# A change to a kernel

A Trainium2 kernel in raw Bass. Each change is traced through the code before it is run; then its result is given, and at the end why.

## The inputs

From the reference program:

~~~python
kernel_name = 'mk_adj_preln_d2_adj_r2_b1ede9'
_drawn_inputs = setup_inputs
def setup_inputs(seed: int=0):
    np.random.seed(seed)
    _w = jnp.asarray
    def _rec_inputs():
        import jax
        import jax.numpy as jnp
        _gk = jax.random.key(seed)
        x = -0.000929 + 1 * jax.random.normal(jax.random.fold_in(_gk, 1), (4096, 128), jnp.float32)
        _a = jax.random.bernoulli(jax.random.fold_in(_gk, 2), 0.00390625, (4096, 4096))
        adj = _a.astype(jnp.int32)
        return (x, adj)
    x, adj = _rec_inputs()
    def _L0_gnn_setup():
        import jax, jax.numpy as jnp
        import numpy as np
        from jax import lax
        N = 4096
        D = 128
        CHUNK = 128
        key = jax.random.key(seed)
        k1, k2 = jax.random.split(key)
        x = jax.random.normal(k1, (N, D), dtype=jnp.float32)
        adj = jax.random.randint(k2, (N, N), 0, 2, dtype=jnp.int32)
        return {'x': x, 'adj': adj}
    _L0_gnn_all = _L0_gnn_setup()
    _L0_gnn_in = {k: v for k, v in _L0_gnn_all.items() if k in ()}
    del _L0_gnn_all
    def _L1_gnn_setup():
        import jax, jax.numpy as jnp
        import numpy as np
        N = 4096
        IN_F = 128
        OUT_F = 128
        ALPHA = 0.2
        NEG_FILL = -9000000000000000.0
        key = jax.random.key(seed)
        k_adj, k_h, k_w, k_a = jax.random.split(key, 4)
        adj = jax.random.randint(k_adj, (N, N), 0, 2, dtype=jnp.int32)
        h = jax.random.normal(k_h, (N, IN_F), dtype=jnp.float32)
        W = jax.random.normal(k_w, (IN_F, OUT_F), dtype=jnp.float32) * (2.0 / (IN_F + OUT_F)) ** 0.5
        a = jax.random.normal(k_a, (2 * OUT_F, 1), dtype=jnp.float32) * (2.0 / (2 * OUT_F + 1)) ** 0.5
        return {'adj': adj, 'h': h, 'W': W, 'a': a}
    _L1_gnn_all = _L1_gnn_setup()
    _L1_gnn_in = {k: v for k, v in _L1_gnn_all.items() if k in ('W', 'a')}
    del _L1_gnn_all
    return {'x': x, 'adj': adj, 'L1_gnn_W': _L1_gnn_in['W'], 'L1_gnn_a': _L1_gnn_in['a']}
def setup_inputs(seed=0):
    import zlib
    import numpy as np
    out = dict(_drawn_inputs(seed))
    spreads = {}
    factors = {}
    for name, (base, spread) in spreads.items():
        noise = np.random.default_rng([zlib.crc32(name.encode()), seed]).standard_normal(out[name].shape)
        drawn = base * np.exp(spread * noise) if base else spread * noise
        out[name] = jnp.asarray(drawn.astype(out[name].dtype))
    for name, factor in factors.items():
        out[name] = (out[name] * factor).astype(out[name].dtype)
    return out
~~~

## The kernel

This version passes the check below. Parts that the changes do not touch are left out, as marked.

~~~python
from contextlib import ExitStack
import concourse.bass as bass
from concourse import mybir
from concourse.alu_op_type import AluOpType as ALU
F32 = mybir.dt.float32
BF16 = mybir.dt.bfloat16
FP8 = mybir.dt.float8e4
I32 = mybir.dt.int32
U32 = mybir.dt.uint32
ACT = mybir.ActivationFunctionType
X = mybir.AxisListType.X
P = 128
TOP = 8
SLOTS = 40
SURE = 8
GR = 4
EPS = 1e-5
# ... lines 18 to 21 left out
LEAST_DEN = 1e-18
MOST_DEN = 1e30
def gnn_layers(nc, x, adj, W, a, out):
    N, D = x.shape
    T = N // P
    NG = T // GR
    GP = GR * P
    CAND = T * TOP
    KC = 512 // P
    NK = T // KC
    TB = 1024 // P
    NT = T // TB
    D1 = D + 1
    XC = 4
    XT = T // XC
    AHEAD = GR * NG
    LUMP = (NG + 1) // 2
    ctx = ExitStack()
    with ctx:
        def sb(name, shape, dt=F32):
            return ctx.enter_context(nc.sbuf_tensor(name, shape, dt))
        def ps(name, shape, dt=F32):
            return ctx.enter_context(nc.psum_tensor(name, shape, dt))
        def sem(name):
            return ctx.enter_context(nc.semaphore(name))
        h_rows = nc.dram_tensor("h_rows", [N, D], F32, kind="Internal").ap()
        maskT_rows = nc.dram_tensor("maskT_rows", [T, P, T, P], FP8, kind="Internal").ap()
        adj_t = sb("adj_t", [P, 2, N], I32)
        x_sb = sb("x_sb", [P, T, D])
        G = sb("G", [P, 2, SLOTS, D])
        attended = sb("attended", [P, T, D1])
        Whg = sb("Whg", [P, T, D1])
        r_all = sb("r_all", [P, N])
        blocks = sb("blocks", [P, GR * GP + 2 * LUMP * GR * GP // 4])
        masks = sb("masks", [P, N])
        weights = blocks[:, 0:GR * GP].rearrange("p (j i) -> p j i", j=GR)
        M = blocks[:, GR * GP:].bitcast(FP8).rearrange("p (b n i q) -> p b n i q", b=2, n=LUMP, i=GR)
        h_sb = blocks[:, 0:N].rearrange("p (t d) -> p t d", t=T)
        sign = masks[:, 0:N // 2].bitcast(BF16)
# ... lines 61 to 82 stand in the diff
        h2 = sb("h2", [P, GR, D])
        h2T_g = sb("h2T_g", [P, GP])
        WhT_g = sb("WhT_g", [P, GP])
        lam = sb("lam", [P, T])
        g_col = sb("g_col", [P, T])
# ... lines 88 to 93 stand in the diff
        a_sb = sb("a_sb", [D, 2])
        a1_all = sb("a1_all", [D, P])
        a2_all = sb("a2_all", [D, P])
        Wa = sb("Wa", [D, 2])
# ... lines 98 to 103 left out
        rden = sb("rden", [P, T])
# ... lines 105 to 116 left out
        p_key = [ps(f"p_key{i}", [P, 512]) for i in range(2)]
        p_att = [ps(f"p_att{i}", [P, 512]) for i in range(2)]
        p_grp = ps("p_grp", [P, 512])
        p_small = ps("p_small", [P, 512])
        x_in = [sem(f"x_in{c}") for c in range(XC)]
        w_in = sem("w_in")
        consts = sem("consts")
# ... lines 124 to 131 left out
        var_ready = sem("var_ready")
        std_ready = sem("std_ready")
        h_ready = sem("h_ready")
# ... lines 135 to 137 left out
        T_ready = sem("T_ready")
        T_copied = sem("T_copied")
        mask_stored = [sem(f"mask_stored{b}") for b in range(2)]
# ... lines 141 to 146 stand in the diff
        zeroed = sem("zeroed")
        turn = sem("turn")
        gathered = [sem(f"gathered{b}") for b in range(2)]
        reduced = sem("reduced")
        shift_ready = sem("shift_ready")
        h2_ready = sem("h2_ready")
        grp_mm = sem("grp_mm")
        grp_copied = sem("grp_copied")
        M_in = [sem(f"M_in{b}") for b in range(2)]
        w_ready = sem("w_ready")
        w_used = sem("w_used")
        att_added = sem("att_added")
        norm_done = sem("norm_done")
# ... lines 160 to 171 left out
        var2_ready = sem("var2_ready")
        std2_ready = sem("std2_ready")
# ... lines 174 to 196 left out
        def lump(g, q):
            if q == 0:
                return 0, (g + 1) // 2, g * g, (g * g + 1) // 2
            if q == 1:
                return (g + 1) // 2, g // 2 + 1, g * g + (g + 1) // 2, ((g + 1) * (g + 1) + 1) // 2
# ... lines 202 to 218 stand in the diff
            with eng.Fori(1, NG - 1) as g:
                for q in range(GR):
                    step(g, q)
        def in_range(t):
            return t if isinstance(t, int) else nc.s_assert_within(
# ... lines 224 to 239 left out
        def _(sp):
# ... lines 241 to 246 left out
            for b in range(2):
                sp.dma_start(adj_t[:, b], adj_tiles[b]).then_inc(adj_in[b], 16)
            for c in range(XC):
                sp.wait_ge(h_ready, c + 1)
                sp.dma_start(rows(h_rows)[:, c * XT:(c + 1) * XT], h_sb[:, c * XT:(c + 1) * XT]).then_inc(h_stored, 16)
            def load_adj(t, q):
                sp.wait_ge(sign_ready, t + 1)
                sp.dma_start(adj_t[:, q % 2], adj_tiles[in_range(t + 2)]).then_inc(adj_in[q % 2], 16)
            def store_mask(t, q):
                sp.wait_ge(T_copied, NT * (t + 1))
                sp.dma_start(maskT_rows[t], maskT[:, q % 2]).then_inc(mask_stored[q % 2], 16)
            def load_lump(g, q):
                if q == 0:
                    for k in range(2):
                        sp.wait_ge(mask_stored[k], 16 * (GR // 2) * (g + 1))
                if isinstance(g, int) and lump(g, q)[1] == 0:
                    return
                b = q % 2
                def one(d, n, k):
                    I, J = group_of(g, q, d)
                    sp.dma_start(M[:, b, k] if isinstance(k, int) else M[:, b, bass.ds(k, 1)].rearrange("p n i q -> p (n i) q"),
                                 maskT_rows.rearrange("(I i) p (J j) r -> I J p i (j r)", i=GR, j=GR)[I, J])\
# ... lines 269 to 282 stand in the diff
                store_mask(q, q)
            over_groups(sp, step)
# ... lines 285 to 290 stand in the diff
                    store_out(g, g % 2)
            for b in range(2):
                sp.wait_ge(out_stored[b], 16 * NG // 2)
            sp.wait_ge(redo_known, 1)
            with sp.If(sp.value_load(redo[0:1, 0:1], min_val=0, max_val=1)):
                for c in range(XC):
                    sp.dma_start(x_sb[:, c * XT:(c + 1) * XT], rows(x)[:, c * XT:(c + 1) * XT]).then_inc(x_again, 16)
# ... lines 298 to 308 left out
                with sp.Fori(1, T // 2) as i:
                    for b in range(2):
                        sp.wait_ge(adj2_used, 2 * i + b - 1)
                        sp.dma_start(adj_t[:, b], adj_tiles[2 * i + b]).then_inc(adj2_in[b], 16)
                        sp.wait_ge(res_ready, 2 * i + b - 1)
                        sp.dma_start(out_tiles[2 * i + b - 2], res[:, b]).then_inc(stored[b], 16)
                for b in range(2):
                    sp.wait_ge(res_ready, T - 1 + b)
                    sp.dma_start(out_tiles[T - 2 + b], res[:, b]).then_inc(stored[b], 16)
                for b in range(2):
                    sp.wait_ge(stored[b], 16 * (T // 2))
# ... lines 320 to 326 stand in the diff
            pool.wait_ge(consts, 3)
# ... lines 328 to 333 stand in the diff
                    G[:, b, k, :], None, h_rows, bass.IndirectOffsetOnAxis(ap=idx[:, b, k:k + 1], axis=0),
                    bounds_check=N - 1, oob_is_err=False).then_inc(gathered[b], 16)
            def gather_while(b, k, n):
                with pool.If(n > k):
# ... lines 338 to 350 left out
        def _(act):
            act.wait_ge(WT_ready, 1)
            act.activation(WT_sb[:], p_grp[:, 0:D], ACT.Copy).then_inc(WT_copied, 1)
# ... lines 354 to 361 stand in the diff
                    act.wait_ge(T_ready, NT * t)
                act.activation(sign, adj_t[:, b], ACT.Sign, accum_out=sign_sum[:, b:b + 1]).then_inc(sign_ready, 1)
                if not (isinstance(t, int) and t < 2):
# ... lines 365 to 386 stand in the diff
                act.activation(WhT_g[:], p_grp[:], ACT.Copy).then_inc(grp_copied, 1)
                act.wait_ge(grp_mm, 4 * g + 3)
# ... lines 389 to 395 stand in the diff
                    act.activation(Whg[:, t, 0:D].rearrange("p t d -> p (t d)"), p_grp[:, q * P:(q + 1) * P], ACT.Copy,
                                   scale=g_col[:, t])
                act.activation(Whg[:, tiles, D:D1].rearrange("p t o -> p (t o)"), g_col[:, tiles], ACT.Copy).then_inc(grp_copied, 1)
            mask(0, 0, 0)
            act.memzero(attended[:]).then_inc(norm_done, 1)
# ... lines 401 to 404 left out
            act.wait_ge(lists_ready, 1)
            for q in range(2, GR):
                mask(q, q % 2, q // 2)
                zero(q, q % 2)
            def step(g, q):
                t = GR * (g + 1) + q
# ... lines 411 to 418 stand in the diff
                act.activation(elu_e(g % 2), elu_neg(g % 2), ACT.Exp).then_inc(elu_exp, 1)
            act.wait_ge(redo_known, 1)
            with act.If(act.value_load(redo[0:1, 0:1], min_val=0, max_val=1)):
                act.wait_ge(var2_ready, 1)
                act.activation(rstd[:], rstd[:], ACT.Sqrt).then_inc(std2_ready, 1)
# ... lines 424 to 434 left out
                with act.Fori(0, T // 2) as i:
                    for b in range(2):
                        t = 2 * i + b
                        act.wait_ge(z_ready, t + 1)
                        act.activation(G0, G0, ACT.Exp, bias=neg_max[:, b:b + 1], accum_out=den[:, b:b + 1]).then_inc(e_ready, 1)
                        for g in range(T // 4):
                            act.wait_ge(eT_ready, t * (T // 4) + g + 1)
                            act.activation(h_sb[:, 4 * g:4 * g + 4, :], p_key[g % 2][:], ACT.Copy).then_inc(eT_copied, 1)
                        act.wait_ge(hm_ready, t + 1)
# ... lines 444 to 450 stand in the diff
            pe.matmul(p_small[:, 0:2], WT_sb[:], a_sb[:], start=True, stop=True).then_inc(Wa_ready, 1)
            pe.wait_ge(Wa_sq, 1)
            pe.matmul(p_small[:, 0:2], ones[:], Wa[:], start=True, stop=True).then_inc(norm_ready, 1)
            pe.wait_ge(bound_ready, 1)
            def transposes(t):
                pe.wait_ge(sign_ready, t + 1)
                for k in range(NT):
                    if not (isinstance(t, int) and NT * t + k < 2):
                        pe.wait_ge(T_copied, NT * t + k - 1)
                    for s in range(TB):
                        j = k * TB + s
                        last = pe.transpose(p_T[k % 2][:, s * P:(s + 1) * P], sign[:, j * P:(j + 1) * P], ident_b[:])
                    last.then_inc(T_ready, 1)
            def keys(t, b):
                for c in range(NK):
# ... lines 466 to 474 stand in the diff
                pe.matmul(p_small[0:1, 0:P], degree[:], ident[:], start=True, stop=True).then_inc(degT_ready, 1)
            def group(g):
                pe.wait_ge(h2_ready, g + 1)
                if not (isinstance(g, int) and g == 0):
                    pe.wait_ge(grp_copied, 4 * g)
                for q in range(GR):
                    last = pe.transpose(p_grp[:, q * P:(q + 1) * P], h2[:, q, :], ident[:])
                last.then_inc(grp_mm, 1)
                pe.wait_ge(grp_copied, 4 * g + 1)
                pe.matmul(p_grp[:], W_sb[:], h2T_g[:], start=True, stop=True).then_inc(grp_mm, 1)
                pe.wait_ge(grp_copied, 4 * g + 2)
                for q in range(GR):
                    pe.matmul(p_small[:, P + q:P + q + 1], WhT_g[:, q * P:(q + 1) * P], a_sb[:, 1:2], start=True, stop=True)
                pe.matmul(p_grp[:], a1_all[:], WhT_g[:], start=True, stop=True).then_inc(grp_mm, 1)
                pe.wait_ge(grp_copied, 4 * g + 3)
# ... lines 490 to 496 stand in the diff
                    for j in range(GR):
                        pe.wait_ge(w_ready, AHEAD + GR * n + j + 1)
                        for i in range(GR):
                            last = pe.matmul(p_att[i // 2][:, i % 2 * D1:(i % 2 + 1) * D1], weights[:, j, i * P:(i + 1) * P],
                                             Whg[:, bass.ds(GR * J + j, 1), :].rearrange("p t d -> p (t d)"),
# ... lines 502 to 509 stand in the diff
                transposes(q + 1)
# ... lines 511 to 531 stand in the diff
            pe.matmul(p_small[0:1, 0:1], lost_row[:, 0:1], ones[:, 0:1], start=True, stop=True).then_inc(lost_sum, 1)
            pe.wait_ge(redo_known, 1)
            with pe.If(pe.value_load(redo[0:1, 0:1], min_val=0, max_val=1)):
                pe.wait_ge(h2_all, 1)
                for g in range(T // 4):
                    if g >= 2:
                        pe.wait_ge(hT_copied, g - 1)
                    for q in range(4):
                        last = pe.transpose(p_key[g % 2][:, q * P:(q + 1) * P], h_sb[:, 4 * g + q, :], ident[:])
                    last.then_inc(hT_ready, 1)
                for g in range(T // 4):
# ... lines 543 to 548 left out
                    for q in range(4):
                        last = pe.matmul(p_att[1][:, q * P:(q + 1) * P], h2T[:, (4 * g + q) * P:(4 * g + q + 1) * P], W_sb[:],
# ... lines 551 to 554 left out
                    for q in range(4):
                        last = pe.matmul(p_small[:, 8 + q:9 + q], WhT[:, (4 * g + q) * P:(4 * g + q + 1) * P], a_sb[:, 0:1],
                                         start=True, stop=True)
                    last.then_inc(W_mm, 1)
                def attend_row(t, b, first):
                    pe.wait_ge(e_ready, t + 1)
                    for g in range(T // 4):
# ... lines 562 to 565 left out
                        for q in range(4):
                            last = pe.transpose(p_key[g % 2][:, q * P:(q + 1) * P], G0[:, 4 * g + q, :], ident[:])
# ... lines 568 to 570 left out
                    for g in range(T // 4):
                        pe.wait_ge(eT_copied, t * (T // 4) + g + 1)
                        for q in range(4):
                            j = 4 * g + q
                            last = pe.matmul(p_att[b][:, 0:D], h_sb[:, j, :], Wh[:, j, :], start=(j == 0), stop=(j == T - 1))
# ... lines 576 to 582 left out
        def _(dve):
            V = nc.vector
            def then(ins):
                dve.drain()
                return ins
# ... lines 588 to 594 stand in the diff
            dve.wait_ge(w_in, 48)
            dve.wait_ge(consts, 1)
            V.tensor_scalar(a1_all[:], ones[:], a_sb[:, 0:1], None, ALU.mult)
            V.tensor_scalar(a2_all[:], ones[:], a_sb[:, 1:2], None, ALU.mult).then_inc(a_ready, 1)
            dve.wait_ge(Wa_ready, 1)
            then(V.tensor_copy(bound[:], p_small[:, 0:2]))
            V.tensor_tensor(Wa[:], bound[:], bound[:], ALU.mult).then_inc(Wa_sq, 1)
            dve.wait_ge(bound_ready, 1)
# ... lines 603 to 629 stand in the diff
                    for s in range(KC):
# ... lines 631 to 711 stand in the diff
                then(V.reciprocal(rden[:, tiles], attended[:, tiles, D:D1].rearrange("p t o -> p (t o)")))
                if I >= 2:
                    dve.wait_ge(out_stored[b], 16 * (I // 2))
                then(V.tensor_tensor(elu_pos(b), attended[:, tiles, 0:D], rden[:, tiles].unsqueeze(2).to_broadcast([P, GR, D]), ALU.mult))
                V.tensor_scalar(elu_neg(b), elu_pos(b), 0.0, None, ALU.min).then_inc(elu_in, 1)
                then(V.scalar_tensor_tensor(elu_pos(b), elu_pos(b), 0.0, x_sb[:, tiles, :], ALU.max, ALU.add))
            def finish(I):
                b = I % 2
                dve.wait_ge(elu_exp, I + 1)
                V.scalar_tensor_tensor(elu_out(b), elu_e(b), -1.0, elu_pos(b), ALU.add, ALU.add).then_inc(out_ready, 1)
            def after(I):
                if I < NG - 1:
                    divide(I)
                if 0 < I:
                    finish(I - 1)
            attend(NG - 1, 0, after)
            attend(NG - 1, 1, after)
            attend(NG - 1, 2)
            attend(NG - 1, 3)
            divide(NG - 1)
            dens = attended[:, :, D:D1].rearrange("p t o -> p (t o)")
            V.tensor_scalar(rden[:], dens, LEAST_DEN, None, ALU.is_ge)
            V.tensor_scalar(lam[:], dens, MOST_DEN, None, ALU.is_le)
            dve.drain()
            then(V.tensor_tensor(rden[:], rden[:], lam[:], ALU.mult))
            then(V.tensor_reduce(lost_row[:, 1:2], rden[:], axis=X, op=ALU.add))
# ... lines 738 to 744 left out
            with dve.If(dve.value_load(redo[0:1, 0:1], min_val=0, max_val=1)):
                dve.sem_inc(back_tile, 1)
                dve.sem_inc(back_used, 2)
                with dve.Fori(0, T) as t:
# ... lines 749 to 753 left out
                    with dve.Fori(0, CH // 2) as c:
                        for b in range(2):
                            dve.wait_ge(back_h[b], t * (16 * CH // 2) + 16 * c + 16)
                            for r in range(T):
                                j = (2 * c + b) * T + r
                                then(V.scalar_tensor_tensor(acc, G[:, b, r, :], key[:, bass.ds(j, 1)], acc, ALU.mult, ALU.max))
# ... lines 760 to 768 stand in the diff
                dve.drain()
                V.tensor_scalar(h_sb, h_sb, 0.0, None, ALU.max).then_inc(h2_all, 1)
                dve.wait_ge(W_copied, T)
                def attend_row(i, b, first):
# ... lines 773 to 815 left out
~~~

## The check

Each version is built for the chip and then run in the instruction-level simulator with its race detector on. The run must end, and the outputs must be finite and agree with the reference within bounds. A version can fail by a data race, a semaphore race, a deadlock, NaN or inf, wrong values, a read of memory that it has not written, or a refusal by the build. The simulator fills memory that was never written with NaN and refuses most reads of bytes that still belong to an earlier tile.

## Change 1, to the kernel above

~~~diff
--- before.py
+++ after.py
@@ -61,22 +61,20 @@
         maskT = masks[:, N // 2:].bitcast(FP8).rearrange("p (b t i) -> p b t i", b=2, t=T)
         assert GR * GP * 4 + 2 * LUMP * GR * GP <= blocks[:].free_nbytes()
         cand = sb("cand", [P, CAND])
-        cand_up = sb("cand_up", [P, CAND])
-        seg_base = sb("seg_base", [P, CAND])
         nbrs = sb("nbrs", [P, SLOTS])
         idx = sb("idx", [P, 2, SLOTS], U32)
         junk = sb("junk", [P, SLOTS])
         degree = sb("degree", [P, 1])
         sign_sum = sb("sign_sum", [P, 2])
-        lost = sb("lost", [P, 3, T])
+        lost = sb("lost", [P, 2, T])
         lost_row = sb("lost_row", [P, 2])
         n_slots = sb("n_slots", [1, 2], I32)
-        landed = sb("landed", [1, 2])
         landed_i = sb("landed_i", [1, 2], I32)
         deg_max = sb("deg_max", [1, 1])
+        deg_junk = sb("deg_junk", [1, P])
         redo = sb("redo", [1, 1], I32)
         nbr_row = sb("nbr_row", [P, D])
-        stats = sb("stats", [P, 2, 6])
+        stats = sb("stats", [P, XT, 6])
         mv = sb("mv", [P, T, 2])
         rstd = sb("rstd", [P, T])
         shift = sb("shift", [P, T])
@@ -88,6 +86,7 @@
         ident = sb("ident", [P, P])
         ident_b = sb("ident_b", [P, P], BF16)
         down_b = sb("down_b", [P, P], BF16)
+        seg_b = sb("seg_b", [P, T, P], BF16)
         ones = sb("ones", [P, P])
         W_sb = sb("W_sb", [D, D])
         WT_sb = sb("WT_sb", [D, D])
@@ -141,6 +140,8 @@
         key_ready = sem("key_ready")
         key_used = sem("key_used")
         passed = sem("passed")
+        act_passed = sem("act_passed")
+        pe_passed = sem("pe_passed")
         deg_ready = sem("deg_ready")
         degT_ready = sem("degT_ready")
         lists_ready = sem("lists_ready")
@@ -202,17 +203,27 @@
             if q == 2:
                 return 0, g // 2, g * g + g + 1, (g * g + g) // 2
             return g // 2, (g + 1) // 2, g * g + g + 1 + g // 2, ((g + 1) * (g + 2)) // 2
+        def due(g, q):
+            if q == GR - 1:
+                return g, 0
+            return None if isinstance(g, int) and g == 0 else (g - 1, q + 1)
         def group_of(g, q, d):
             return (d, g) if q < 2 else (g, d)
-        def blocks_of(eng, g, q, body, straight=False):
-            lo, n, number, _ = lump(g, q)
-            if isinstance(g, int) and (straight or n < 2):
-                for k in range(n):
-                    body(lo + k, number + k, k)
+        def part(eng, g, q, lo, hi, body):
+            first, n, number, _ = lump(g, q)
+            if isinstance(g, int):
+                for k in range(lo, min(hi, n)):
+                    body(first + k, number + k, k)
                 return
-            guard = ExitStack() if isinstance(g, int) else eng.If(n > 0)
-            with guard, eng.Fori(0, n) as k:
-                body(lo + k, number + k, k)
+            most = lump(NG - 2 if q == 0 else NG - 3, q)[1]
+            if lo >= most:
+                return
+            if hi - lo == 1:
+                with eng.If(n > lo):
+                    body(first + lo, number + lo, lo)
+            else:
+                with eng.If(n > lo), eng.Fori(lo, n) as k:
+                    body(first + k, number + k, k)
         def over_groups(eng, step):
             for q in range(GR):
                 step(0, q)
@@ -269,14 +280,15 @@
                         .then_inc(M_in[b], 16)
                 read = ((g * (2 * g - 1) + 1) // 2, g * g, g * g + (g + 1) // 2, g * g + g + 1)[q]
                 sp.wait_ge(w_ready, AHEAD + GR * read)
-                blocks_of(sp, g, q, one)
+                part(sp, g, q, 0, LUMP, one)
             def step(g, q):
                 t = GR * (g + 1) + q
                 if q < 2:
                     load_adj(t, q)
                 else:
                     unless_last(sp, g, lambda: load_adj(t, q))
-                load_lump(g, q)
+                if not (q < 2 and isinstance(g, int) and g == 0):
+                    load_lump(*((g - 1, q + 2) if q < 2 else (g, q - 2)))
                 store_mask(t, q)
             for q in range(GR):
                 load_adj(q, q)
@@ -285,6 +297,8 @@
             def store_out(g, b):
                 sp.wait_ge(out_ready, g + 1)
                 sp.dma_start(out_groups[g], elu_out(b)).then_inc(out_stored[b], 16)
+            load_lump(NG - 2, 2)
+            load_lump(NG - 2, 3)
             for q, groups in enumerate(((), (0, 1), (2, 3, 4), (5, 6, 7))):
                 load_lump(NG - 1, q)
                 for g in groups:
@@ -320,7 +334,7 @@
         @block.gpsimd
         def _(pool):
             pool.memset(ones[:], 1.0).then_inc(consts, 1)
-            pool.iota(seg_base[:], [[-P, T], [0, TOP]], base=N - P, channel_multiplier=0,
+            pool.iota(seg_b[:], [[-P, T], [0, P]], base=N - P, channel_multiplier=0,
                       allow_small_or_imprecise_dtypes=True).then_inc(consts, 1)
             pool.iota(down_b[:], [[0, P]], base=P, channel_multiplier=-1,
                       allow_small_or_imprecise_dtypes=True).then_inc(consts, 1)
@@ -328,6 +342,8 @@
             for m, src in ((ident, ones), (ident_b, ones), (down_b, down_b)):
                 pool.affine_select(out=m[:], in_=src[:], compare_op=ALU.is_equal, fill=0.0,
                                    base=0, pattern=[[-1, P]], channel_multiplier=1).then_inc(consts, 1)
+            pool.affine_select(out=seg_b[:], in_=seg_b[:], compare_op=ALU.is_equal, fill=0.0,
+                               base=0, pattern=[[0, T], [-1, P]], channel_multiplier=1).then_inc(consts, 1)
             pool.wait_ge(h_stored, 16 * XC)
             def gather(b, k):
                 pool.indirect_dma_start(
@@ -354,8 +370,16 @@
             act.wait_ge(norm_ready, 1)
             act.activation(bound[:], p_small[:, 0:2], ACT.Sqrt, scale=float(D)).then_inc(bound_ready, 1)
             for c in range(XC):
+                tiles = slice(c * XT, (c + 1) * XT)
                 act.wait_ge(var_ready, c + 1)
-                act.activation(rstd[:, c * XT:(c + 1) * XT], rstd[:, c * XT:(c + 1) * XT], ACT.Sqrt).then_inc(std_ready, 1)
+                act.activation(rstd[:, tiles], rstd[:, tiles], ACT.Sqrt).then_inc(std_ready, 1)
+                act.wait_ge(shift_ready, c + 1)
+                for t in range(c * XT, (c + 1) * XT):
+                    last = act.activation(h_sb[:, t, :], x_sb[:, t, :], ACT.Relu, bias=shift[:, t:t + 1], scale=rstd[:, t:t + 1])
+                last.then_inc(h_ready, 1)
+            def wait(s, value):
+                act.wait_ge(s, value)
+                act.sem_inc(act_passed, 1)
             def mask(t, b, turn2):
                 act.wait_ge(adj_in[b], 16 * (turn2 + 1))
                 if not (isinstance(t, int) and t == 0):
@@ -365,22 +389,22 @@
                     act.wait_ge(mask_stored[b], 16 * turn2)
                     act.wait_ge(key_ready, NK * (t - 1))
                 for k in range(NT):
-                    act.wait_ge(T_ready, NT * t + k + 1)
+                    wait(T_ready, NT * t + k + 1)
                     act.activation(maskT[:, b, k * TB:(k + 1) * TB, :], p_T[k % 2][:], ACT.Relu, saturate=False).then_inc(T_copied, 1)
             def zero(t, b):
                 if not (isinstance(t, int) and t < 2):
                     act.wait_ge(reduced, t - 1)
                 act.memzero(G[:, b]).then_inc(zeroed, 1)
+            def norm(g):
+                act.wait_ge(var_ready, XC + g + 1)
+                act.activation(rstd[:, 0:GR], rstd[:, 0:GR], ACT.Sqrt).then_inc(std_ready, 1)
+                act.wait_ge(shift_ready, XC + g + 1)
+                for q in range(GR):
+                    last = act.activation(h2[:, q, :], x_sb[:, bass.ds(GR * g + q, 1), :].rearrange("p t d -> p (t d)"),
+                                          ACT.Relu, bias=shift[:, q:q + 1], scale=rstd[:, q:q + 1])
+                last.then_inc(h2_ready, 1)
             def group(g):
-                act.wait_ge(var_ready, XC + g + 1)
                 tiles = bass.ds(GR * g, GR)
-                act.activation(rstd[:, tiles], rstd[:, tiles], ACT.Sqrt).then_inc(std_ready, 1)
-                act.wait_ge(shift_ready, g + 1)
-                for q in range(GR):
-                    t = bass.ds(GR * g + q, 1)
-                    last = act.activation(h2[:, q, :], x_sb[:, t, :].rearrange("p t d -> p (t d)"), ACT.Relu,
-                                          bias=shift[:, t], scale=rstd[:, t])
-                last.then_inc(h2_ready, 1)
                 act.wait_ge(grp_mm, 4 * g + 1)
                 act.activation(h2T_g[:], p_grp[:], ACT.Copy).then_inc(grp_copied, 1)
                 act.wait_ge(grp_mm, 4 * g + 2)
@@ -389,7 +413,7 @@
                 act.activation(r_all[:, bass.ds(GP * g, GP)], p_grp[:], ACT.Exp, bias=r_bias[:], scale=REST)
                 act.activation(lam[:, tiles], p_small[:, P:P + GR], ACT.Exp, bias=r_bias[:], scale=-REST)
                 act.activation(g_col[:, tiles], p_small[:, P:P + GR], ACT.Exp, bias=g_bias[:]).then_inc(grp_copied, 1)
-                act.wait_ge(grp_mm, 4 * g + 4)
+                wait(grp_mm, 4 * g + 4)
                 act.drain()
                 for q in range(GR):
                     t = bass.ds(GR * g + q, 1)
@@ -411,8 +435,11 @@
                 mask(t, q % 2, 2 * (g + 1) + q // 2)
                 zero(t, q % 2)
                 if q == 1:
+                    norm(g)
+                if q == 2:
                     group(g)
             over_groups(act, step)
+            norm(NG - 1)
             group(NG - 1)
             for g in range(NG):
                 act.wait_ge(elu_in, g + 1)
@@ -444,7 +471,7 @@
                         act.activation(he[:], hm[:], ACT.Exp).then_inc(he_ready, 1)
         @block.tensor
         def _(pe):
-            pe.wait_ge(consts, 6)
+            pe.wait_ge(consts, 7)
             pe.wait_ge(w_in, 48)
             pe.transpose(p_grp[:, 0:D], W_sb[:], ident[:]).then_inc(WT_ready, 1)
             pe.wait_ge(WT_copied, 1)
@@ -466,9 +493,11 @@
                     pe.wait_ge(T_copied, NT * t + c * KC // TB + 1)
                     if not (isinstance(t, int) and NK * t + c < 2):
                         pe.wait_ge(key_used, NK * t + c - 1)
+                    pe.sem_inc(pe_passed, 1)
                     for s in range(KC):
-                        last = pe.matmul(p_key[c % 2][:, s * P:(s + 1) * P], maskT[:, b, c * KC + s, :], down_b[:],
-                                         start=True, stop=True)
+                        one, seg = maskT[:, b, c * KC + s, :], p_key[c % 2][:, s * P:(s + 1) * P]
+                        pe.matmul(seg, one, down_b[:], start=True, stop=False)
+                        last = pe.matmul(seg, one, seg_b[:, c * KC + s, :], start=False, stop=True)
                     last.then_inc(key_ready, 1)
             def turn_degree(t):
                 pe.wait_ge(deg_ready, t + 1)
@@ -490,7 +519,7 @@
                 for q in range(GR):
                     last = pe.matmul(p_grp[:, q * P:(q + 1) * P], h2T_g[:, q * P:(q + 1) * P], W_sb[:], start=True, stop=True)
                 last.then_inc(grp_mm, 1)
-            def attend(g, q):
+            def attend(g, q, lo=0, hi=LUMP):
                 def one(d, n, k):
                     I, J = group_of(g, q, d)
                     pe.wait_ge(att_added, n + 1)
@@ -502,8 +531,9 @@
                                              start=(j == 0 and i % 2 == 0), stop=(j == GR - 1 and i % 2 == 1),
                                              skip_group_check=True)
                         last.then_inc(w_used, 1)
-                pe.wait_ge(grp_copied, 4 * g + 4)
-                blocks_of(pe, g, q, one)
+                if lo == 0:
+                    pe.wait_ge(grp_copied, 4 * g + 4)
+                part(pe, g, q, lo, hi, one)
             transposes(0)
             for q in range(GR):
                 keys(q, q % 2)
@@ -511,21 +541,25 @@
                 turn_degree(q)
             def step(g, q):
                 t = GR * (g + 1) + q
+                now = due(g, q)
                 keys(t, q % 2)
-                if q < GR - 1:
+                if q < 2:
                     transposes(t + 1)
-                else:
+                elif q == 3:
                     unless_last(pe, g, lambda: transposes(t + 1))
+                if now:
+                    attend(*now, 0, 1)
                 turn_degree(t)
-                if q == 0:
+                if now:
+                    attend(*now, 1, 2)
+                    attend(*now, 2, LUMP)
+                if q == 2:
                     group(g)
-                    if not isinstance(g, int):
-                        attend(g - 1, GR - 1)
-                else:
-                    attend(g, q - 1)
+                    transposes(t + 1)
             over_groups(pe, step)
+            for q in range(1, GR):
+                attend(NG - 2, q)
             group(NG - 1)
-            attend(NG - 2, GR - 1)
             for q in range(GR):
                 attend(NG - 1, q)
             pe.wait_ge(lost_ready, 1)
@@ -588,7 +622,7 @@
             def wait(s, value):
                 dve.wait_ge(s, value)
                 dve.sem_inc(passed, 1)
-            then(V.memset(landed[:], 0.0))
+            then(V.memset(landed_i[:], 0))
             dve.sem_inc(w_used, GR)
             dve.sem_inc(w_ready, AHEAD)
             dve.sem_inc(att_added, 1)
@@ -603,27 +637,28 @@
             then(V.tensor_scalar(g_bias[:], bound[:, 1:2], -SLACK, None, ALU.mult))
             then(V.tensor_tensor(r_bias[:], bound[:, 0:1], bound[:, 1:2], ALU.max))
             V.tensor_scalar(r_bias[:], r_bias[:], -REST * SLACK, None, ALU.mult).then_inc(bias_ready, 1)
-            def moments(t):
+            def moments(t, q):
                 tile = x_sb[:, bass.ds(t, 1), :].rearrange("p t d -> p (t d)")
                 then(V.bn_stats(stats[:, 0, :], tile))
-                then(V.bn_aggr(mv[:, bass.ds(t, 1), :].rearrange("p t d -> p (t d)"), stats[:, 0, :]))
-            def scale_and_shift(tiles, n, n_std, ready, sem_std):
-                var = mv[:, tiles, 1:2].rearrange("p t o -> p (t o)")
-                mean = mv[:, tiles, 0:1].rearrange("p t o -> p (t o)")
-                V.tensor_scalar(rstd[:, tiles], var, EPS, None, ALU.add).then_inc(ready, 1)
-                dve.wait_ge(sem_std, n_std)
+                V.bn_aggr(mv[:, q, :], stats[:, 0, :])
+            def variance(tiles):
+                dve.drain()
+                return V.tensor_scalar(rstd[:, tiles], mv[:, tiles, 1:2].rearrange("p t o -> p (t o)"), EPS, None, ALU.add)
+            def scale_and_shift(tiles):
                 then(V.reciprocal(rstd[:, tiles], rstd[:, tiles]))
-                return V.scalar_tensor_tensor(shift[:, tiles], mean, -1.0, rstd[:, tiles], ALU.mult, ALU.mult)
+                return V.scalar_tensor_tensor(shift[:, tiles], mv[:, tiles, 0:1].rearrange("p t o -> p (t o)"), -1.0,
+                                              rstd[:, tiles], ALU.mult, ALU.mult)
             for c in range(XC):
                 dve.wait_ge(x_in[c], 16)
-                with dve.Fori(c * XT, (c + 1) * XT) as t:
-                    moments(t)
-                tiles = slice(c * XT, (c + 1) * XT)
-                then(scale_and_shift(tiles, XT, c + 1, var_ready, std_ready))
-                for t in range(c * XT, (c + 1) * XT):
-                    V.tensor_scalar(h_sb[:, t, :], x_sb[:, t, :], rstd[:, t:t + 1], shift[:, t:t + 1], ALU.mult, ALU.add)
+                for t in range(XT):
+                    V.bn_stats(stats[:, t, :], x_sb[:, c * XT + t, :])
                 dve.drain()
-                V.tensor_scalar(h_sb[:, tiles, :], h_sb[:, tiles, :], 0.0, None, ALU.max).then_inc(h_ready, 1)
+                for t in range(XT):
+                    V.bn_aggr(mv[:, c * XT + t, :], stats[:, t, :])
+                variance(slice(c * XT, (c + 1) * XT)).then_inc(var_ready, 1)
+                dve.wait_ge(std_ready, c + 1)
+                scale_and_shift(slice(c * XT, (c + 1) * XT)).then_inc(shift_ready, 1)
+            dve.wait_ge(h_ready, XC)
             def find(t, b):
                 for c in range(NK):
                     wait(key_ready, NK * t + c + 1)
@@ -631,81 +666,103 @@
                         j = c * KC + s
                         last = V.max(cand[:, j * TOP:(j + 1) * TOP], p_key[c % 2][:, s * P:(s + 1) * P])
                     last.then_inc(key_used, 1)
+            def lists(t, b):
                 dve.drain()
                 V.tensor_reduce(lost[:, 0, bass.ds(t, 1)], cand[:].rearrange("p (s k) -> p s k", k=TOP)[:, :, TOP - 1], axis=X, op=ALU.max)
-                then(V.tensor_tensor(cand_up[:], cand[:], seg_base[:], ALU.add))
-                then(V.scalar_tensor_tensor(cand[:], cand[:], float(N), cand_up[:], ALU.mult, ALU.min))
                 for r in range(SLOTS // TOP):
                     then(V.max(nbrs[:, r * TOP:(r + 1) * TOP], cand[:]))
                     if r < SLOTS // TOP - 1:
                         then(V.match_replace(cand[:], nbrs[:, r * TOP:(r + 1) * TOP], cand[:], 0.0))
                 V.tensor_scalar(junk[:], nbrs[:], 0.0, None, ALU.is_gt, ALU.add, accum_out=degree[:]).then_inc(deg_ready, 1)
                 V.tensor_scalar(idx[:, b], nbrs[:], -1.0, float(N), ALU.mult, ALU.add)
-                V.tensor_copy(lost[:, 1, bass.ds(t, 1)], nbrs[:, SLOTS - 1:SLOTS])
                 dve.drain()
-                V.tensor_tensor(lost[:, 2, bass.ds(t, 1)], sign_sum[:, b:b + 1], degree[:], ALU.not_equal)
+                V.scalar_tensor_tensor(lost[:, 1, bass.ds(t, 1)], sign_sum[:, b:b + 1], degree[:], nbrs[:, SLOTS - 1:SLOTS],
+                                       ALU.not_equal, ALU.max)
                 dve.wait_ge(degT_ready, t + 1)
-                then(V.tensor_reduce(deg_max[:], p_small[0:1, 0:P], axis=X, op=ALU.max))
-                then(V.tensor_scalar(deg_max[:], deg_max[:], float(SURE), None, ALU.max))
+                then(V.tensor_scalar(deg_junk[:], p_small[0:1, 0:P], float(SURE), None, ALU.max, ALU.max, accum_out=deg_max[:]))
                 V.tensor_copy(n_slots[:, b:b + 1], deg_max[:])
-                then(V.scalar_tensor_tensor(landed[:, b:b + 1], deg_max[:], 16.0, landed[:, b:b + 1], ALU.mult, ALU.add))
-                V.tensor_copy(landed_i[:, b:b + 1], landed[:, b:b + 1]).then_inc(lists_ready, 1)
+                V.scalar_tensor_tensor(landed_i[:, b:b + 1], deg_max[:], 16.0, landed_i[:, b:b + 1], ALU.mult, ALU.add)
                 dve.drain()
+                dve.sem_inc(lists_ready, 1)
             def reduce(t, b):
                 tile = x_sb[:, bass.ds(t, 1), :].rearrange("p t d -> p (t d)")
                 n = dve.value_load(landed_i[0:1, b:b + 1], min_val=16, max_val=16 * SLOTS * T)
                 dve.wait_ge(gathered[b], n)
                 then(V.tensor_reduce(nbr_row[:], G[:, b].rearrange("p k d -> p d k"), axis=X, op=ALU.max).then_inc(reduced, 1))
-                then(V.tensor_tensor(tile, tile, nbr_row[:], ALU.add))
-                moments(t)
-            def group(g):
-                tiles = bass.ds(GR * g, GR)
-                scale_and_shift(tiles, GR, XC + g + 1, var_ready, std_ready).then_inc(shift_ready, 1)
-            def attend(g, q, after=None):
-                b = q % 2
-                _, _, _, m_in = lump(g, q)
+                V.tensor_tensor(tile, tile, nbr_row[:], ALU.add)
+            def attend_in(g, q):
+                wait(grp_copied, 4 * g + 4)
+                wait(M_in[q % 2], 16 * lump(g, q)[3])
+            def weigh(g, q, d, n, k):
+                I, J = group_of(g, q, d)
+                r = r_all[:, bass.ds(GP * I, GP)].rearrange("p (i r) -> p i r", i=GR)
+                for j in range(GR):
+                    dve.wait_ge(w_used, GR * n + j + 1)
+                    mask = (M[:, q % 2, k, :, j * P:(j + 1) * P] if isinstance(k, int) else
+                            M[:, q % 2, bass.ds(k, 1), :, j * P:(j + 1) * P].rearrange("p n i q -> p (n i) q"))
+                    V.scalar_tensor_tensor(weights[:, j, :].rearrange("p (i r) -> p i r", i=GR), r,
+                                           lam[:, bass.ds(GR * J + j, 1)], mask, ALU.max, ALU.mult).then_inc(w_ready, 1)
+            def add_up(g, q, d, n, k):
+                I, J = group_of(g, q, d)
+                dve.wait_ge(w_used, GR * n + 2 * GR)
+                for h in range(2):
+                    rows_h = attended[:, bass.ds(GR * I + 2 * h, 2), :].rearrange("p t d -> p (t d)")
+                    last = V.tensor_tensor(rows_h, rows_h, p_att[h][:, 0:2 * D1], ALU.add)
+                last.then_inc(att_added, 1)
+            def attend(g, q, after=None, lo=0):
                 def one(d, n, k):
-                    I, J = group_of(g, q, d)
-                    r = r_all[:, bass.ds(GP * I, GP)].rearrange("p (i r) -> p i r", i=GR)
-                    for j in range(GR):
-                        dve.wait_ge(w_used, GR * n + j + 1)
-                        mask = (M[:, b, k, :, j * P:(j + 1) * P] if isinstance(k, int) else
-                                M[:, b, bass.ds(k, 1), :, j * P:(j + 1) * P].rearrange("p n i q -> p (n i) q"))
-                        V.scalar_tensor_tensor(weights[:, j, :].rearrange("p (i r) -> p i r", i=GR), r,
-                                               lam[:, bass.ds(GR * J + j, 1)], mask, ALU.max, ALU.mult).then_inc(w_ready, 1)
-                    dve.wait_ge(w_used, GR * n + 2 * GR)
-                    for h in range(2):
-                        rows_h = attended[:, bass.ds(GR * I + 2 * h, 2), :].rearrange("p t d -> p (t d)")
-                        last = V.tensor_tensor(rows_h, rows_h, p_att[h][:, 0:2 * D1], ALU.add)
-                    last.then_inc(att_added, 1)
-                    dve.drain()
+                    weigh(g, q, d, n, k)
+                    add_up(g, q, d, n, k)
                     if after:
+                        dve.drain()
                         after(d)
-                if isinstance(g, int) and lump(g, q)[1] == 0:
-                    return
-                wait(grp_copied, 4 * g + 4)
-                wait(M_in[b], 16 * m_in)
-                blocks_of(dve, g, q, one, after is not None)
+                if lo == 0 and not (isinstance(g, int) and lump(g, q)[1] == 0):
+                    attend_in(g, q)
+                part(dve, g, q, lo, LUMP, one)
+            def just(g, q, k, body):
+                part(dve, g, q, k, k + 1, lambda d, n, k: body(g, q, d, n, k))
             for q in range(GR):
                 find(q, q % 2)
-                if q == 0:
-                    dve.wait_ge(norm_done, 1)
+                lists(q, q % 2)
                 if q:
                     reduce(q - 1, (q - 1) % 2)
+                    moments(q - 1, q - 1)
+            dve.wait_ge(norm_done, 1)
             def step(g, q):
                 t = GR * (g + 1) + q
+                now = due(g, q)
+                if q == 1:
+                    wait(std_ready, XC + g + 1)
+                    scale_and_shift(slice(0, GR)).then_inc(shift_ready, 1)
                 find(t, q % 2)
+                if now and isinstance(now[0], int) and lump(*now)[1] == 0:
+                    now = None
+                if now:
+                    attend_in(*now)
+                    just(*now, 0, weigh)
+                lists(t, q % 2)
+                if now:
+                    just(*now, 0, add_up)
+                    just(*now, 1, weigh)
                 reduce(t - 1, (q + 1) % 2)
+                if now:
+                    just(*now, 1, add_up)
+                else:
+                    dve.drain()
+                moments(t - 1, (q - 1) % GR)
                 if q == 0:
-                    group(g)
-                    if not isinstance(g, int):
-                        attend(g - 1, GR - 1)
-                else:
-                    attend(g, q - 1)
+                    variance(slice(0, GR)).then_inc(var_ready, 1)
+                if now:
+                    attend(*now, lo=2)
             over_groups(dve, step)
+            for q in range(1, GR):
+                attend(NG - 2, q)
             reduce(T - 1, 1)
-            group(NG - 1)
-            attend(NG - 2, GR - 1)
+            dve.drain()
+            moments(T - 1, GR - 1)
+            variance(slice(0, GR)).then_inc(var_ready, 1)
+            dve.wait_ge(std_ready, XC + NG)
+            scale_and_shift(slice(0, GR)).then_inc(shift_ready, 1)
             def divide(I):
                 b = I % 2
                 tiles = slice(GR * I, GR * (I + 1))
@@ -760,9 +817,16 @@
                             dve.sem_inc(back_used, 1)
                 dve.wait_ge(x_again, 16 * XC)
                 then(V.tensor_tensor(x_sb[:], x_sb[:], nbr_max, ALU.add))
-                with dve.Fori(0, T) as t:
-                    moments(t)
-                then(scale_and_shift(slice(0, T), T, 1, var2_ready, std2_ready))
+                for c in range(XC):
+                    for t in range(XT):
+                        V.bn_stats(stats[:, t, :], x_sb[:, c * XT + t, :])
+                    dve.drain()
+                    for t in range(XT):
+                        V.bn_aggr(mv[:, c * XT + t, :], stats[:, t, :])
+                    dve.drain()
+                variance(slice(0, T)).then_inc(var2_ready, 1)
+                dve.wait_ge(std2_ready, 1)
+                then(scale_and_shift(slice(0, T)))
                 with dve.Fori(0, T) as t:
                     V.tensor_scalar(h_sb[:, bass.ds(t, 1), :], x_sb[:, bass.ds(t, 1), :], rstd[:, bass.ds(t, 1)],
                                     shift[:, bass.ds(t, 1)], ALU.mult, ALU.add)
~~~

### Trace

1. Hunks in order.
- Buffers: `cand_up`, `seg_base`, `landed` go. `lost` is [P,2,T], `stats` is [P,XT,6], and `deg_junk` and `seg_b` (bf16 [P,32,128], 8 KiB per partition) come in.
- Semaphores: `act_passed`, `pe_passed`.
- Helpers: `due`, and `part` for `blocks_of`.
- SP: lump loads move two steps later.
- Pool: iota and affine_select on `seg_b`, so `consts` reaches 7.
- ACT: writes `h_sb` with Relu; `norm` at q==1, `group` at q==2.
- PE: key matmuls become pairs into `p_key`; `group` moves to q==2 and the attends are split.
- DVE: `moments(t, q)`, `variance`, `scale_and_shift`, `find`/`lists` split, `reduce` without its last drain, `weigh`/`add_up` split, new step order.
- Redo branch: moments by chunk.

2. Constants. N=4096, D=128, T=32, NG=8, NK=8, NT=4, XC=4, XT=8, LUMP=4. Growth in SBUF is about 6.7 KiB. Buffers in lines 98-116 are left out, so the total cannot be formed. The visible ones come to roughly 202,400 B against about 212,800 B, so nothing printed shows an overflow.

3. Are the new keys right? `down_b` has 128-i on its diagonal, and `seg_b` has 3968-128s. Every value is exact in bf16: 128-i is at most 128, and the segment bases are multiples of 128 up to 31*128. The sum in fp32 PSUM is 4096-(128s+i), or 0 where the mask is 0. That equals the former min(cand*N, cand+base). `idx` = 4096-value gives j, and 4096 for an empty slot, which `bounds_check=N - 1` skips.

4. Do the pairs lose a partial sum? `start=True` for segment s is followed at once by `start=False` on the same columns. The next segment's start clears the bank's bits, but segment s has already finished and its data stays, as the Trainium skill's PSUM page states. This closes.

5. Is `seg_b` ready? The iota is the second increment. `pool.wait_ge(consts, 3)` stands before the selects, the select increments to 7, and PE has `pe.wait_ge(consts, 7)`. DVE no longer reads a segment base. Closed.

6. First phase on DVE. Eight `bn_stats` go into separate rows of `stats`, then a drain, eight `bn_aggr`, and the drain in `variance`. For c=0, `var_ready` 1 leads to ACT Sqrt, `std_ready` 1, reciprocal with a drain, and `shift_ready` 1. ACT writes `h_sb` and raises `h_ready` 1. SP stores after `h_ready, c + 1`. The `bn_stats` of chunk c+1 overwrite `stats` only after the drain in `variance`. This order holds.

7. `lists(t, b)`. `find` ends without a drain, but `lists` opens with one. The match_replace chain is drained. `degree` and `nbrs` are read by the `lost` instruction after `dve.drain()`. `deg_max` is drained by `then`. `landed_i` takes deg_max*16 in place and is zeroed at the start. `dve.drain(); dve.sem_inc(lists_ready, 1)` publishes `idx` and `n_slots`. `idx[:, b]` is rewritten at t+2, after `reduce(t)` waited on `gathered[b]`. The accumulate with `max` follows the form of the passing `ALU.add` accumulate; the Trainium skill does not say which ops are allowed there.

8. `reduce` and what follows it. The old lines were `then(V.tensor_tensor(tile, tile, nbr_row[:], ALU.add))` and `moments(t)`. The new last line is `V.tensor_tensor(tile, tile, nbr_row[:], ALU.add)`, with no `then`. Who reads the tile next? In the opening loop at q=1:
- `find(1, 1)`, `lists(1, 1)`
- `reduce(0, 0)`, whose add writes `x_sb[:, 0, :]`
- `moments(0, 0)`, whose first instruction is `then(V.bn_stats(stats[:, 0, :], tile))` with tile = `x_sb[:, 0, :]`

Does a drain stand between them? `then` drains after the instruction it wraps, so the drain here follows `bn_stats`. `moments` has none at its head, and the loop body has none between the two calls. Nor is there a semaphore wait. The pair is a same-engine read-after-write. The Trainium skill's VectorE page says the pipeline flush does not make this safe, and that a semaphore or an intervening op removes the stale read. Trips q=2 (tile 1) and q=3 (tile 2) repeat it.

9. Is it only the opening? In `step`, the `else` branch has `dve.drain()` for `now` None, and the tail has `reduce(T - 1, 1)` followed by `dve.drain()`. With `now` set, only `just(*now, 1, add_up)` stands between. At runtime g=1, q=2, due is (0,3), where lump has n=(0+1)//2 = 0, so `eng.If(n > 1)` is not taken and `moments` follows the add without a drain. When it is taken, the wait is on `w_used`, raised by PE for weights issued before the add, so it does not order the add either. The fault recurs there.

10. `p_small`. In PE's step q=2 with g=0, `turn_degree(6)` writes `p_small[0:1, 0:P]`, then `group(0)` writes `p_small[:, P + q]` after `h2_ready` 1 and `grp_copied` 2. `h2_ready` comes from ACT `norm(0)` at q==1, whose `shift_ready` DVE raised before `find(5)`. DVE reads `p_small[0:1, 0:P]` in `lists(6)`. No attend stands between, since due(0,2) is None... a correction: due(0,2) has g int 0, hence None, as used. Does ACT supply an order? `zero(6)` waits `reduced` 5 only, met in step(0,1). So the PE writes and the ACT read of one bank and quadrant are unordered with the DVE read. The PSUM page asks for guarding by bank × quadrant. In the old order, `h2_ready` followed DVE's `reduce`, which came after that read. This is a second fault of the same kind, though the timing leaves a wide gap.

11. Deadlock? Step(0,1): ACT mask(5) needs PE transposes(5), issued in step(0,0). `norm(0)` needs `var_ready` 5 from DVE step(0,0), then `shift_ready` 5 from the head of DVE step(0,1). PE transposes(6) waits on the sign of mask(6), which ACT reaches after `norm(0)`. Step(0,2): PE reaches `group(0)` after `turn_degree(6)`, and DVE `lists(6)` has raised `deg_ready` 7 by then. No cycle appears.

12. `add_up` on the same `attended` rows for successive k: PE waits `att_added` n+1 before the next products, and DVE waits for those through `w_used`, so the chain is ordered. `h2` is rewritten by `norm(g+1)` after ACT `group(g)` saw `grp_mm` 4g+1. Good.

13. Weighing. The missing drain between the add on `x_sb` and `bn_stats` occurs on every schedule and is met at tile 0, well before the `p_small` conflict at t=6. The remaining doubts, SBUF total and accumulate op, show no printed fault. The forecast is a data race on `x_sb[:, 0, :]` within the Vector engine.

Verdict before the run: it fails with a data race (chance of passing: 8 in 100).

### Result

The version failed with a data race.

~~~text
RaceCondition: Single-core race (core 0)
READ(x_sb) without proper synchronization with prior op WRITE(x_sb) which is DVE instruction #182, but this READ is only synchronized with DVE instructions through #181.
Prior Instruction I-5505 : DVE TensorTensor out=[dt.float32@x_sb_set:[[4096, 128], [1, 128]]] in=[dt.float32@x_sb_set:[[4096, 128], [1, 128]], dt.float32@nbr_row_set:[[128, 128], [1, 128]]] op=AluOpType.add 
Current Instruction I-5506 : DVE BNStats out=[dt.float32@stats_set:[[48, 128], [1, 6]]] in=[dt.float32@x_sb_set:[[4096, 128], [1, 128]]] 
~~~

## Trying a fix

Step 8 found it: I-5505, DVE #182, is the `x_sb` add in `reduce(0, 0)`; I-5506 is `bn_stats` in `moments(0, 0)`, ordered only through #181. A drain heading `moments` covers every call. `divide(NG - 1)` likewise reads `attended` undrained after `attend(NG - 1, 3)`.

~~~diff
--- before.py
+++ after.py
@@ -639,4 +639,5 @@
             V.tensor_scalar(r_bias[:], r_bias[:], -REST * SLACK, None, ALU.mult).then_inc(bias_ready, 1)
             def moments(t, q):
+                dve.drain()
                 tile = x_sb[:, bass.ds(t, 1), :].rearrange("p t d -> p (t d)")
                 then(V.bn_stats(stats[:, 0, :], tile))
@@ -786,4 +787,5 @@
             attend(NG - 1, 2)
             attend(NG - 1, 3)
+            dve.drain()
             divide(NG - 1)
             dens = attended[:, :, D:D1].rearrange("p t o -> p (t o)")
~~~

The first drain orders the add before `bn_stats` on all paths, and the last `bn_aggr` before `stats` is rewritten. The second orders the final sums before `reciprocal`. Drains change no semaphore count and take no space. A hidden fault may remain: `group(0)` writes other columns of the `p_small` bank while `lists(6)` may read it, and left-out readers of `lost` are unseen. A pass is somewhat likelier than not. Chance of passing: 66 in 100.

The patched version failed with a data race.

~~~text
PsumBankConflict: PSUM bank conflict (core 0): PE WRITE(p_small) and the earlier DVE READ(p_small) both use PSUM bank 7, partitions 0-31, and nothing orders them: the earlier instruction is DVE instruction #441 and engine PE is only synchronized with DVE instructions through #438. Two engines may not access one 2048-byte PSUM bank within the same 32-partition quadrant at the same time, reads included and whether or not their bytes overlap (here partitions 0-0 on DVE and 0-127 on PE): the bank is one single-ported RAM per partition and the hardware does not arbitrate. On trn2 the NEFF runs to completion and NRT reports TRAINIUM_NC_ERROR_TYPE_PSUM_COLLISION (NRT_EXEC_COMPLETED_WITH_ERR, code 1004), a colliding read can return corrupted data and a colliding Activation or DVE write is mostly dropped; measured for every pairing of a PE write, an Activation read or write and a DVE read or write in one block, clean across quadrants and across banks. Order the two with a semaphore wait, or put them on different banks. (neuron-cc's scheduler fences such pairs, in a pass concourse does not run
~~~

### A second try, on top of the first

The first fault is gone: the `x_sb` read no longer stops the run, and a second fault that it hid shows, the one of step 10. The message names no tile; its PE write to partitions 0-127 is the `p_small[:, P + q:P + q + 1]` matmul of `group`. DVE #441, on partition 0, is the `deg_junk` read in `lists`; PE knows DVE only through #438. Moving `group(g)` to q == 2 set it off: `h2_ready` now rests on `shift_ready`, raised before `find(t, 2 % 2)`, and `turn_degree(t)` only precedes the read. In step(0, 2) no attend intervenes. PE must wait for `lists(t)`, which raises `lists_ready` to `t + 1` after a drain. The wait belongs in `step`: the last `group(NG - 1)` is already ordered by its `h2_ready`.

~~~diff
--- before.py
+++ after.py
@@ -555,4 +555,5 @@
                     attend(*now, 2, LUMP)
                 if q == 2:
+                    pe.wait_ge(lists_ready, t + 1)
                     group(g)
                     transposes(t + 1)
~~~

At t = 6 the wait asks for 7, the count after `lists(0)` to `lists(6)`. That call needs only `turn_degree(6)` and earlier PE work, so no cycle forms. Later increments follow the counted ones on DVE. ACT reads `p_small` after the matmul, and `turn_degree(7)` follows ACT's `grp_copied` count 3, so `lists(7)` is ordered too. Left-out users of `lists_ready` and later phases remain the risk. Chance of passing: 76 in 100.

The patched version passed the check.

The pass confirms both orders together. The drain at `moments` showed its effect in the second run; the one before `divide(NG - 1)` was tested by no run alone. The wait cures the `p_small` fault, but stands ahead of the whole of `group`, so it also holds the `p_grp` transposes and first matmul, which do not touch `p_small`, until `lists(t)` has ended. The drains under `else` and after `reduce(T - 1, 1)` are now redundant. That `lists_ready` rises once a tile rests partly on left-out lines. The patched version was not run on a chip.

## Why change 1 failed

Two rules decide. A Vector instruction that reads what the one before it wrote needs an order between them: the message says so, and the Trainium skill's VectorE page agrees that the DRAIN after every DVE op, which is not the kernel's explicit `dve.drain()`, does not make that safe. Before the change, the `then` around the add gave it.

The second is that two engines may not use one PSUM bank in one quadrant at once, different bytes included. The second message and the skill's PSUM page give it. Before the change, DVE raised `var_ready` and `shift_ready` for `group` only after the degree read and `reduce` of the same step.

Harm of the first on a chip is unclear: the VectorE page's stale reads were of a [P,1] scalar operand and of a tile's tail, and this read is of a whole tile. For the second, the message reports collisions measured on trn2. All three runs here were in the simulator.

The trace in hindsight. The forecast was right. Step 8 decided the first run, and step 10's `p_small` fault stopped the second, once the first was mended.

Step 2 is false: "about 6.7 KiB". The growth is 8192 - 2048 - 128 - 8 + 512 + 144 = 6664 B, 6.5 KiB.

The trace missed another missing drain: `attend(NG - 1, 3)` adds to `attended` rows that `divide(NG - 1)` then reads. The patched version has `dve.drain()` there; no run reported it.

Step 9's path, with `now` set, is covered by the drain at the head of `moments`; no message named it.

The build got past the SBUF total, which step 2 left open, and the patched version passed with the accumulate with `max`, which step 7 left open.

To carry over. When a change drops a drain wrapper from the last instruction of a raw Vector helper, or makes a drain conditional, check for each caller whether a later Vector instruction reads or rewrites the bytes written there, or rewrites bytes read there (as `bn_stats` rewrites the `stats` that `bn_aggr` reads), and look between the two for a drain, or for a semaphore wait that is met only after the earlier one has completed. When it moves a PSUM access, or the signal that orders one, check for an order against other engines' accesses to the same bank and quadrant, even at different columns.
